# A change to a kernel

A Trainium2 kernel in raw Bass. Each change is traced through the code before it is run; then its result is given, and at the end why.

## The kernel

This version passes the check below. Parts that the changes do not touch are left out, as marked.

~~~python
import concourse.bass as bass
from concourse import mybir
from contextlib import ExitStack
ALU = mybir.AluOpType
ACT = mybir.ActivationFunctionType
AX = mybir.AxisListType
F32 = mybir.dt.float32
F32R = mybir.dt.float32r
I32 = mybir.dt.int32
F16 = mybir.dt.float16
P = 128
H = 512
KC = H // P
NB = 4
S = 512
TT = S // P
NT = NB * TT
TOK = NB * S
T = 64
CT = (NB + 1) * T
NH, HD = 16, 32
PAIRS = NH // 2
E = 8
I = 1024
TOPK = 2
GU = 4
DH = 2
PW = 4 * 512
IC = I // P
MAXT = TOK * TOPK // P + E - 1
V_ORDER = (3, 0, 1, 2)
SLOTT = MAXT + 3
EPS = 1e-5
INV_SCALE = float(HD) ** -0.5
CLIP = 50.0 / INV_SCALE
NEG_BIG = -3.0e38
HW = H + E
def flamingo_gated_block(nc, x, ctx_t, mask, w_attn, b_cols, b_rows, gates, gate_t, w_exp, out):
    st = ExitStack()
    with st:
        def sb(name, shape, dt=F32, scope=st):
            return scope.enter_context(nc.sbuf_tensor(name, shape, dt))
        def sem(name):
            return st.enter_context(nc.semaphore(name))
        bank = [st.enter_context(nc.psum_tensor(f"bank{i}", [P, 512], F32)) for i in range(8)]
        h_dram = nc.dram_tensor("h_rows", [TOK + P, HW], F32).ap()
# ... lines 47 to 71 left out
        pa = ExitStack()
        o_un = sb("o_un", [P, KC, S], F32, pa)
        sc = sb("sc", [P, 2, S], F32, pa)
# ... lines 75 to 86 left out
        q_hi = sb("q_hi", [P, KC, S], F32R, pa)
        q_lo = sb("q_lo", [P, KC, S], F32R, pa)
# ... lines 89 to 97 left out
        v_all = sb("v_all", [P, NB + 1, H], F32, pa)
        kbd_hi = sb("kbd_hi", [P, KC, P], F32R, pa)
        kbd_lo = sb("kbd_lo", [P, KC, P], F32R, pa)
        vbd_hi = sb("vbd_hi", [P, KC, 2, 4, HD], F32R, pa)
        vbd_lo = sb("vbd_lo", [P, KC, 2, 4, HD], F32R, pa)
        hsel = sb("hsel", [P, P + NH], F32R, pa)
        bsel = sb("bsel", [NH, KC, 4, HD], F32R, pa)
        den = sb("den", [NH, S], F32, pa)
        rden = sb("rden", [NH, S], F32, pa)
        r_hi = sb("r_hi", [NH, S], F32R, pa)
        r_lo = sb("r_lo", [NH, S], F32R, pa)
        xs = sb("xs", [P, TT, H], F32, pa)
        hs = sb("hs", [P, TT, H], F32, pa)
        rows = sb("rows", [P, 4, H], F32, pa)
        o_n = sb("o_n", [P, 2, S], F32, pa)
        bcol = sb("bcol", [P, 2, KC], F32, pa)
        lim = sb("lim", [P, NB], F32, pa)
# ... lines 115 to 132 left out
        raw = sb("raw", [P, GU + DH, PW], F32, pe_)
# ... lines 134 to 173 left out
        base = sb("base", [P, E], F32, pr)
# ... lines 175 to 183 left out
        def f32(ap):
            return ap.bitcast(F32)
        wload = [sem(f"attn_weights{w}_loaded") for w in range(4)]
        cload, xload, rload, crload, setup = (sem(n) for n in
            ("constants_loaded", "x_loaded", "residual_loaded", "context_loaded", "pool_setup"))
# ... lines 189 to 196 left out
        q_mm, q_h, q_l = sem("q_product"), sem("q_hi_done"), sem("q_lo_done")
        s_mm, s_clip, s_exp, e_h, e_l = (sem(n) for n in
            ("scores_product", "scores_clipped", "exp_done", "exp_hi_done", "exp_lo_done"))
        pair_mm, o_ev, den_c, den_r, r_h, r_l, r_mm, o_nd, o_h, o_l = (sem(n) for n in
            ("pair_product", "context_copied", "sums_copied", "sums_inverted", "inverse_hi", "inverse_lo",
             "inverse_spread", "context_normalised", "o_hi_done", "o_lo_done"))
# ... lines 203 to 220 left out
        def product3(eng, psum, a_hi, a_lo, b_hi, b_lo, n=KC, first=True, last=True):
            for k in range(n):
                for j, (a, b) in enumerate(((a_hi, b_hi), (a_hi, b_lo), (a_lo, b_hi))):
                    mm = eng.matmul(psum, a(k), b(k), start=(first and k == 0 and j == 0),
                                    stop=(last and k == n - 1 and j == 2))
            return mm
        weight_halves = ((wk_hi[:, :, :], wk_lo[:, :, :]), (wv_hi[:, :, :], wv_lo[:, :, :]),
                         (w_hi[:, 0, :, :], w_lo[:, 0, :, :]), (w_hi[:, 1, :, :], w_lo[:, 1, :, :]))
        def h_bank(t, tail):
            return bank[t % 2 + (4 if tail and t >= 2 else 0)]
        def v_heads(n, q, g):
            v = v_all[g * T:g * T + T, bass.ds(n + 1 - g, 1), :].rearrange("p o (m a d) -> p (o m) a d", m=KC, a=4)
            return v[:, :, 2 * q + g, :]
        def plain(eng):
            eng.wait_ge(wload[0], 16)
        @block.sync
        def _(sp):
            sp.sem_inc(x1_store, 16 * TT)
            sp.sem_inc(h_store, 16 * TT)
            sp.dma_start(c_raw[:, :, :], ctx_t).then_inc(crload, 16)
            for w in range(2):
                sp.dma_start(raw[:, w, :], w_attn[w]).then_inc(wload[w], 16)
            sp.dma_start(xs[:, :, :], x_b[0]).then_inc(xload, 16)
            for w in range(2, 4):
                sp.dma_start(raw[:, w, :], w_attn[w]).then_inc(wload[w], 16)
            sp.wait_ge(w_lo_done, 4)
            def stores(n):
                for t in range(TT):
                    sp.wait_ge(x1_done, n * TT + t + 1)
                    sp.dma_start(out_rows[n * TT + t], xr[:, t, :]).then_inc(x1_store, 16)
                    sp.wait_ge(h_done, n * TT + t + 1)
                    sp.dma_start(h_rows[n * TT + t], dh[:, t, :]).then_inc(h_store, 16)
            def batch(b, back, front):
                if front:
                    sp.wait_ge(hs_done, b * TT + TT)
                    sp.dma_start(xs[:, :, :], x_b[b + 1]).then_inc(xload, 16)
                if back:
                    stores(b - 1)
                sp.wait_ge(x1_store, (b + 1) * 16 * TT)
                sp.dma_start(xr[:, :, :], x_b[b]).then_inc(rload, 16)
            batch(0, False, True)
            with sp.Fori(1, NB - 1) as b:
                batch(b, True, True)
            batch(NB - 1, True, False)
            sp.wait_ge(o_nd, NT)
            sp.wait_ge(e_l, NB * PAIRS)
            for p in range(2):
                sp.dma_start(raw[:, p, :], w_exp[0, p]).then_inc(raw_in[p], 16)
            sp.wait_ge(d_mm, NT)
            for p in range(2, GU):
                sp.dma_start(raw[:, p, :], w_exp[0, p]).then_inc(raw_in[p], 16)
            stores(NB - 1)
            sp.wait_ge(x1_store, 16 * (NT + TT))
            sp.wait_ge(h_store, 16 * (NT + TT))
            sp.wait_ge(lg_done, TT + NT)
            for p in range(GU, GU + DH):
                sp.dma_start(raw[:, p, :], w_exp[0, p]).then_inc(raw_in[p], 16)
            sp.wait_ge(cw_ready, 1)
            sp.dma_start(h_cw, cw[:, :, :]).then_inc(cw_store, 16)
            sp.wait_ge(gath, 16)
            with sp.Fori(1, E) as e:
                for p in range(GU):
                    sp.wait_ge(gu_split, (e - 1) * GU + p + 1)
                    sp.dma_start(raw[:, p, :], w_exp[e, p]).then_inc(raw_in[p], 16)
                for p in range(DH):
                    sp.wait_ge(dn_split, (e - 1) * DH + p + 1)
                    sp.dma_start(raw[:, GU + p, :], w_exp[e, GU + p]).then_inc(raw_in[GU + p], 16)
        @block.vector
        def _(dve):
# ... lines 290 to 292 left out
            dve.wait_ge(c_h, 1)
            dve.tensor_tensor(c_lo[:, :, :], c_raw[:, :, :], f32(c_hi[:, :, :]), ALU.subtract).then_inc(c_l, 1)
            def split_weight(w):
                hi, lo = (a.rearrange("p k n -> p (k n)") for a in weight_halves[w])
                dve.wait_ge(w_hi_done, w + 1)
                dve.tensor_tensor(lo, raw[:, w, :], f32(hi), ALU.subtract).then_inc(w_lo_done, 1)
            def ln_statistics(n, tiles=range(TT)):
                for t in tiles:
                    if t == 0:
                        dve.wait_ge(xload, (n + 1) * 16)
                    bn = dve.bn_stats(st_a[:, t, :], xs[:, t, :])
                if TT - 1 not in tiles:
                    return
                bn.then_inc(ln_stats, 1)
                plain(dve)
                dve.wait_ge(ln_stats, n + 1)
                for t in range(TT):
                    bn = dve.bn_aggr(mv_a[:, t, :], st_a[:, t, :])
                bn.then_inc(ln_mean, 1)
                dve.wait_ge(ln_mean, n + 1)
                dve.tensor_scalar(mn_a[:, :], mv_a[:, :, 0], -1.0, None, ALU.mult)
                dve.tensor_scalar(ve_a[:, :], mv_a[:, :, 1], EPS, None, ALU.add).then_inc(ln_var, 1)
            def x_low(n, k):
                dve.wait_ge(xt_h, n * KC + k + 1)
                dve.tensor_tensor(xt_lo[:, k, :], bank[k % 2][:, :], f32(xt_hi[:, k, :]),
                                  ALU.subtract).then_inc(xt_l, 1)
            def q_low(n, m):
                dve.wait_ge(q_h, n * KC + m + 1)
                dve.scalar_tensor_tensor(out=q_lo[:, m, :], in0=bank[2 + m % 2][:, :], scalar=bcol[:, 0, m:m + 1],
                                         in1=f32(q_hi[:, m, :]), op0=ALU.add, op1=ALU.subtract).then_inc(q_l, 1)
            def k_low(n):
                for g in range(4):
                    r = slice(g * HD, g * HD + HD)
                    c = slice((g % 2) * T, (g % 2) * T + T)
                    dve.wait_ge(k_h, n * 4 + g + 1)
                    dve.tensor_tensor(kbd_lo[r, :, c], k_all[r, :, bass.ds(n * T, T)], f32(kbd_hi[r, :, c]),
                                      ALU.subtract).then_inc(k_l, 1)
            def v_low(n):
                for i in range(4):
                    q, g = i // 2, i % 2
                    r = slice(g * T, g * T + T)
                    dve.wait_ge(v_h, n * 4 + i + 1)
                    dve.tensor_tensor(vbd_lo[r, :, q, 2 * q + g, :], v_heads(n, q, g),
                                      f32(vbd_hi[r, :, q, 2 * q + g, :]), ALU.subtract).then_inc(v_l, 1)
            def invert_sums(n):
                dve.wait_ge(den_c, n + 1)
                dve.reciprocal(rden[:, :], den[:, :]).then_inc(den_r, 1)
                dve.wait_ge(den_r, n + 1)
                dve.tensor_scalar(r_hi[:, :], rden[:, :], 1.0, None, ALU.mult).then_inc(r_h, 1)
                dve.wait_ge(r_h, n + 1)
                dve.tensor_tensor(r_lo[:, :], rden[:, :], f32(r_hi[:, :]), ALU.subtract).then_inc(r_l, 1)
            def normalise(n, m):
                dve.wait_ge(r_mm, n * KC + m + 1)
                dve.wait_ge(o_ev, n * KC + m + 1)
                if m >= 2:
                    dve.wait_ge(o_l, n * KC + m - 1)
                dve.tensor_tensor(o_n[:, m % 2, :], bank[m % 2][:, :], o_un[:, m, :], ALU.mult).then_inc(o_nd, 1)
            def update_and_residual(n, u, r):
                if r is not None:
# ... lines 352 to 354 left out
                    dve.scalar_tensor_tensor(out=xr[:, r, :], in0=dh[:, r, :], scalar=rs[:, r:r + 1],
                                             in1=xr[:, r, :], op0=ALU.mult, op1=ALU.add).then_inc(x1_done, 1)
                    dve.wait_ge(x1_done, n * TT + r + 1)
                    dve.bn_stats(st6h[:, r, :], xr[:, r, :]).then_inc(hstats, 1)
                if u is not None:
                    dve.wait_ge(h_store, (n + 1) * 16 * TT)
                    dve.wait_ge(d_mm, n * TT + u + 1)
                    dve.scalar_tensor_tensor(out=dh[:, u, :], in0=bank[2 + u % 2][:, :], scalar=tg[:, 2:3],
                                             in1=rows[:, 1, :], op0=ALU.mult, op1=ALU.add).then_inc(d_ready, 1)
                if r is not None:
                    plain(dve)
# ... lines 366 to 370 left out
                if r is not None:
                    dve.wait_ge(hmean, n * TT + r + 1)
                    dve.tensor_scalar(veh[:, r:r + 1], mvh[:, r, 1:2], EPS, None, ALU.add).then_inc(hvar, 1)
                if u is not None:
                    plain(dve)
                    dve.wait_ge(dstats, n * TT + u + 1)
                    dve.bn_aggr(mv[:, u, :], st6[:, u, :]).then_inc(dmean, 1)
                    dve.wait_ge(dmean, n * TT + u + 1)
                    dve.tensor_scalar(ve[:, u:u + 1], mv[:, u, 1:2], EPS, None, ALU.add).then_inc(dvar, 1)
                    dve.scalar_tensor_tensor(out=dh[:, u, :], in0=dh[:, u, :], scalar=mv[:, u, 0:1],
                                             in1=rows[:, 2, :], op0=ALU.subtract, op1=ALU.mult).then_inc(dgam, 1)
            def normalised(n, t):
                dve.wait_ge(hrstd, n * TT + t + 1)
                dve.tensor_scalar(dh[:, t, :], xr[:, t, :], mvh[:, t, 0:1], rsh[:, t:t + 1],
                                  ALU.subtract, ALU.mult).then_inc(h_done, 1)
            def keep_logits(n, t, tail=False):
                dve.wait_ge(lg_mm, n * TT + t + 1)
                dve.tensor_copy(logits_t[:, bass.ds((n * TT + t) * P, P)],
                                h_bank(t, tail)[0:E, 0:P]).then_inc(lg_done, 1)
            def batch(b, back, front):
                for s in range(PAIRS + 1):
                    if s < PAIRS:
                        dve.wait_ge(s_mm, b * PAIRS + s + 1)
                        if s >= 2 or back:
                            dve.wait_ge(s_exp, b * PAIRS + s - 1)
                        dve.tensor_scalar(sc[:, s % 2, :], bank[4 + s % 2][:, :], lim[:, bass.ds(b, 1)], -CLIP,
                                          ALU.min, ALU.max).then_inc(s_clip, 1)
                    if s == 0:
                        if back:
                            normalise(b - 1, 0)
                            normalise(b - 1, 1)
                        q_low(b, 2)
                        if back:
                            v_low(b)
                            normalise(b - 1, 2)
                            normalise(b - 1, 3)
                        q_low(b, 3)
                    if s in (1, 2) and front:
                        ln_statistics(b + 1, range(2 * s - 2, 2 * s))
                    if 4 <= s < 8 and back:
                        normalised(b - 1, s - 4)
                    if s == 4 and front:
                        x_low(b + 1, 0)
                        x_low(b + 1, 1)
                    if 2 <= s < 7 and back:
                        update_and_residual(b - 1, s - 2 if s < 6 else None, s - 3 if s > 2 else None)
                    if s == 4 and front:
                        x_low(b + 1, 2)
                        x_low(b + 1, 3)
                    if s in (6, 7) and front:
                        q_low(b + 1, s - 6)
                    if s >= 6 and back:
                        keep_logits(b - 1, s - 6)
                if front:
                    k_low(b + 1)
                if back:
                    keep_logits(b - 1, 3)
                invert_sums(b)
# ... lines 429 to 432 left out
            dve.tensor_scalar(tg[:, 2:3], gsc[:, 2:3], 0.0, 0.3, ALU.max, ALU.min).then_inc(dset, 1)
            dve.tensor_scalar(lim[:, :], mask_sb[:, :], 0.5, 2.0 * CLIP, ALU.is_gt, ALU.mult).then_inc(dset, 1)
            dve.wait_ge(dset, 2)
            dve.wait_ge(gates_ready, 1)
            dve.tensor_scalar(lim[:, :], lim[:, :], -CLIP, None, ALU.add).then_inc(dset, 1)
            dve.tensor_scalar(rows[:, 1, :], rows[:, 1, :], tg[:, 2:3], None, ALU.mult).then_inc(dset, 1)
            dve.tensor_scalar(rows[:, 2:4, :], rows[:, 2:4, :], tg[:, 0:1], None, ALU.mult).then_inc(dset, 1)
            dve.wait_ge(dset, 5)
            dve.wait_ge(kv_mm, 1)
# ... lines 442 to 445 left out
            def v_bias(i, places):
                dve.wait_ge(kv_mm, i + 2)
                for place in places:
                    dve.tensor_tensor(v_all[:, place, :], bank[2 + (place - 1) % NB][:, :], rows[:, 0, :],
                                      ALU.add).then_inc(kv_sb, 1)
# ... lines 451 to 481 left out
            def split_lo(dst, hi, p, done):
                dve.tensor_tensor(dst.rearrange("p k n -> p (k n)"), raw[:, p, :],
                                  f32(hi.rearrange("p k n -> p (k n)")), ALU.subtract).then_inc(done, 1)
            def first_gu(p):
                dve.wait_ge(gu_hi, p + 1)
                split_lo(g_lo[:, p, :, :], g_hi[:, p, :, :], p, gu_split)
            step = [0]
            def link(ins):
                step[0] += 1
                ins.then_inc(rt, 1)
                dve.wait_ge(rt, step[0])
            def bc(ap):
                return ap.to_broadcast(NE3)
# ... lines 495 to 497 left out
            def choose(c, lg, m):
                link(dve.tensor_reduce(m[:, :, 0], lg, AX.X, ALU.max))
                link(dve.tensor_tensor(eq[:, :, :], lg, bc(m[:, :, :]), ALU.is_equal))
                link(dve.scalar_tensor_tensor(out=tmp3[:, :, :], in0=eq[:, :, :], scalar=-float(E),
                                              in1=iota_e[:, :, :], op0=ALU.mult, op1=ALU.add))
                link(dve.tensor_reduce(i1[:, :, 0], tmp3[:, :, :], AX.X, ALU.min))
                link(dve.tensor_tensor(oh[:, c, :, :], iota_e2[:, :, :], bc(i1[:, :, :]), ALU.is_equal))
# ... lines 505 to 569 left out
            dve.tensor_tensor(gt_lo[:, :, :].rearrange("p k n -> p (k n)"), bank[6][:, :],
                              f32(gt_hi[:, :, :].rearrange("p k n -> p (k n)")), ALU.subtract).then_inc(gt_l, 1)
            first_gu(1)
            first_gu(2)
            first_gu(3)
            used = dve.value_load(n_tiles[0:1, 0:1], min_val=1, max_val=MAXT)
            with dve.Fori(0, used) as g:
# ... lines 577 to 579 left out
                def hidden_lo(p):
                    dve.wait_ge(hd_h, g * GU + p + 1)
                    dve.tensor_tensor(hd_lo[:, 2 * p:2 * p + 2, :].rearrange("p k n -> p (k n)"),
                                      bank[4 + p % 2][:, 0:256],
                                      f32(hd_hi[:, 2 * p:2 * p + 2, :].rearrange("p k n -> p (k n)")),
                                      ALU.subtract).then_inc(hd_l, 1)
                def next_lo(p):
                    dve.wait_ge(gu_hi, expert * GU + GU + p + 1)
                    split_lo(g_lo[:, p, :, :], g_hi[:, p, :, :], p, gu_split)
                def down_lo(p):
                    dve.wait_ge(dn_h, expert * DH + p + 1)
                    split_lo(dn_lo[:, p, :, :], dn_hi[:, p, :, :], GU + p, dn_split)
                with dve.If(first):
                    down_lo(0)
                for p in range(GU):
                    dve.wait_ge(silu_done, g * GU + p + 1)
                    dve.tensor_tensor(hid[:, p, :], silu[:, p, :], bank[p][:, 256:512], ALU.mult).then_inc(hid_done, 1)
                    if p >= 2:
                        hidden_lo(p - 2)
# ... lines 599 to 607 left out
                dve.tensor_tensor(gt_lo[:, :, :].rearrange("p k n -> p (k n)"), bank[6][:, :],
                                  f32(gt_hi[:, :, :].rearrange("p k n -> p (k n)")), ALU.subtract).then_inc(gt_l, 1)
                with dve.If(last):
                    next_lo(2)
                    next_lo(3)
        @block.gpsimd
        def _(pool):
            pool.memset(ident[:, :], 0.0).then_inc(setup, 1)
            pool.wait_ge(setup, 1)
            pool.affine_select(out=ident[:, :], in_=ident[:, :], compare_op=ALU.not_equal, fill=1.0,
                               base=0, pattern=[[-1, P]], channel_multiplier=1).then_inc(setup, 1)
            pool.memset(mhalf[:, :], -0.5).then_inc(setup, 1)
            for tile in (kbd_hi, kbd_lo, vbd_hi, vbd_lo, hsel):
                pool.memset(f32(tile[:]), 0.0).then_inc(setup, 1)
            pool.memset(rden[:, :], 1.0).then_inc(setup, 1)
            pool.wait_ge(setup, 9)
            for g in range(2):
                pool.memset(f32(hsel[g * T:g * T + T, NH - 2 + g:NH - 1 + g]), 1.0).then_inc(setup, 1)
            pool.affine_select(out=bsel[:, :, :, :], in_=rden[:, :].rearrange("p (m a d) -> p m a d", m=KC, a=4),
                               compare_op=ALU.is_equal,
                               fill=0.0, base=0, pattern=[[-4, KC], [-1, 4], [0, HD]],
                               channel_multiplier=1).then_inc(setup, 1)
            pool.dma_start(out_rows[NT], f32(kbd_hi[:, :, :]).rearrange("p k n -> p (k n)")).then_inc(pad_store, 16)
            pool.dma_start(h_rows[NT], f32(kbd_hi[:, :, :]).rearrange("p k n -> p (k n)")).then_inc(pad_store, 16)
            pool.dma_start(pad_cw, f32(kbd_hi[:, 0, 0:E])).then_inc(pad_store, 16)
            def ln_inverse(n):
                pool.wait_ge(ln_var, n + 1)
                pool.tensor_tensor(rs_a[:, :], ve_a[:, :], mhalf[:, :], ALU.pow).then_inc(ln_rstd, 1)
                pool.wait_ge(ln_rstd, n + 1)
                pool.tensor_tensor(nm_a[:, :], mn_a[:, :], rs_a[:, :], ALU.mult).then_inc(ln_bias, 1)
            def o_low(n, m):
                pool.wait_ge(o_h, n * KC + m + 1)
                pool.tensor_tensor(o_lo[:, m, :], o_n[:, m % 2, :], f32(o_hi[:, m, :]), ALU.subtract).then_inc(o_l, 1)
            def add_beta(n, t):
                pool.wait_ge(rload, (n + 1) * 16)
                pool.tensor_tensor(xr[:, t, :], xr[:, t, :], rows[:, 3, :], ALU.add).then_inc(xb_done, 1)
            def inverse_delta(n, t):
                pool.wait_ge(dvar, n * TT + t + 1)
                pool.tensor_tensor(rs[:, t:t + 1], ve[:, t:t + 1], mhalf[:, 0:1], ALU.pow).then_inc(drstd, 1)
            def inverse_h(n, t):
                pool.wait_ge(hvar, n * TT + t + 1)
                pool.tensor_tensor(rsh[:, t:t + 1], veh[:, t:t + 1], mhalf[:, 0:1], ALU.pow).then_inc(hrstd, 1)
            def batch(b, back, front):
                for s in range(PAIRS + 1):
                    if s < PAIRS:
                        pool.wait_ge(e_h, b * PAIRS + s + 1)
                        pool.tensor_tensor(ex_lo[:, s % 2, :], ex[:, s % 2, :], f32(ex_hi[:, s % 2, :]),
                                           ALU.subtract).then_inc(e_l, 1)
                    if s == 0 and back:
                        for m in range(KC):
                            o_low(b - 1, m)
                    if s == 2 and front:
                        ln_inverse(b + 1)
                    if 2 <= s < 6 and back:
                        inverse_delta(b - 1, s - 2)
                    if 3 <= s < 7 and back:
                        inverse_h(b - 1, s - 3)
                    if 1 <= s < 5 and back:
                        add_beta(b - 1, s - 1)
            pool.wait_ge(setup, 12)
            ln_inverse(0)
            def pattern(ap, pat, base_, cm):
                pool.iota(ap, pattern=pat, base=base_, channel_multiplier=cm,
                          allow_small_or_imprecise_dtypes=True).then_inc(rt_pool, 1)
            pattern(iota_e[:, :, :], [[0, NT], [1, E]], -E, 0)
            pattern(iota_e2[:, :, :], [[0, NT], [1, E]], -2 * E, 0)
# ... lines 674 to 682 left out
            pool.affine_select(out=upper[:, :], in_=upper[:, :], compare_op=ALU.is_gt, fill=0.0,
                               base=0, pattern=[[1, P]], channel_multiplier=-1).then_inc(rt_pool, 1)
            pool.affine_select(out=tri[:, :, :], in_=tri[:, :, :], compare_op=ALU.is_ge, fill=0.0,
                               base=0, pattern=[[1, E], [-1, E]], channel_multiplier=0).then_inc(rt_pool, 1)
            pool.wait_ge(dset, 5)
            batch(0, False, True)
# ... lines 689 to 699 left out
            for c in range(TOPK):
                pool.tensor_tensor(tok_tile[:, c, :, :], oh_tile[:, c, :, :],
                                   tok1[:, :].unsqueeze(2).to_broadcast([P, NT, SLOTT]), ALU.mult).then_inc(rt_pool, 1)
            pool.wait_ge(slots, 1)
            pool.wait_ge(h_store, 16 * (NT + TT))
            pool.wait_ge(cw_store, 16)
            pool.wait_ge(pad_store, 48)
            def gather():
                pool.indirect_dma_start(out=xg[:, 0:HW], out_offset=None, in_=h_dram[:, :],
                                        in_offset=bass.IndirectOffsetOnAxis(ap=g_idx[:, 0:1], axis=0)
                                        ).then_inc(gath, 16)
# ... lines 711 to 745 left out
        def _(act):
# ... lines 747 to 754 left out
            def split_weight(w):
                act.wait_ge(wload[w], 16)
                hi = weight_halves[w][0].rearrange("p k n -> p (k n)")
                act.activation(hi, raw[:, w, :], ACT.Copy).then_inc(w_hi_done, 1)
            def normalise_x(n, tiles=range(TT)):
                act.wait_ge(ln_bias, n + 1)
                for t in tiles:
                    act.activation(hs[:, t, :], xs[:, t, :], ACT.Identity, scale=rs_a[:, t:t + 1],
                                   bias=nm_a[:, t:t + 1]).then_inc(hs_done, 1)
            def x_high(n, chunks=range(KC)):
                for k in chunks:
                    act.wait_ge(xt_tr, n * KC + k + 1)
                    act.activation(xt_hi[:, k, :], bank[k % 2][:, :], ACT.Copy).then_inc(xt_h, 1)
            def q_high(n, m):
                act.wait_ge(q_mm, n * KC + m + 1)
                act.activation(q_hi[:, m, :], bank[2 + m % 2][:, :], ACT.Identity,
                               bias=bcol[:, 0, m:m + 1]).then_inc(q_h, 1)
            def k_high(n):
                for g in range(4):
                    r = slice(g * HD, g * HD + HD)
                    act.activation(kbd_hi[r, :, (g % 2) * T:(g % 2) * T + T], k_all[r, :, bass.ds(n * T, T)],
                                   ACT.Copy).then_inc(k_h, 1)
            def v_high(n):
                for i in range(4):
                    q, g = i // 2, i % 2
                    act.activation(vbd_hi[g * T:g * T + T, :, q, 2 * q + g, :], v_heads(n, q, g),
                                   ACT.Copy).then_inc(v_h, 1)
            def o_high(n, m):
                act.wait_ge(o_nd, n * KC + m + 1)
                act.activation(o_hi[:, m, :], o_n[:, m % 2, :], ACT.Copy).then_inc(o_h, 1)
            def h_copy(n, t, tail=False):
                act.wait_ge(h_tr, n * TT + t + 1)
                if tail and t >= 2:
                    act.wait_ge(lg_mm, n * TT + t - 1)
                act.activation(ht[:, t % 2, :, :].rearrange("p k n -> p (k n)"), h_bank(t, tail)[:, :],
                               ACT.Copy).then_inc(h_ev, 1)
            def batch(b, back, front):
                for s in range(PAIRS + 1):
                    if s == 0:
                        q_high(b, 2)
                    if s < PAIRS:
                        act.wait_ge(s_clip, b * PAIRS + s + 1)
                        if s >= 2 or back:
                            act.wait_ge(e_l, b * PAIRS + s - 1)
                        act.activation(ex[:, s % 2, :], sc[:, s % 2, :], ACT.Exp, scale=INV_SCALE).then_inc(s_exp, 1)
                        act.wait_ge(s_exp, b * PAIRS + s + 1)
                        if s >= 2 or back:
                            act.wait_ge(pair_mm, b * PAIRS + s - 1)
                        act.activation(ex_hi[:, s % 2, :], ex[:, s % 2, :], ACT.Copy).then_inc(e_h, 1)
                    if s == 0:
                        if back:
                            o_high(b - 1, 0)
                            o_high(b - 1, 1)
                        q_high(b, 3)
                        if back:
                            o_high(b - 1, 2)
                            o_high(b - 1, 3)
                    if s == 3 and front:
                        normalise_x(b + 1)
                    if s == 4 and front:
                        x_high(b + 1)
                    if s in (6, 7) and front:
                        q_high(b + 1, s - 6)
                    if s == PAIRS and front:
                        act.wait_ge(s_mm, b * PAIRS + PAIRS)
                        k_high(b + 1)
                    if s >= 5 and back:
                        h_copy(b - 1, s - 5)
                    if s >= 2 and s % 2 == 0:
                        act.wait_ge(pair_mm, b * PAIRS + s)
                        if s == PAIRS:
                            act.activation(den[:, :], bank[7][0:NH, :], ACT.Copy, scale=1.0 + 1e-8).then_inc(den_c, 1)
                        act.activation(o_un[:, s // 2 - 1, :], bank[6][:, :], ACT.Copy).then_inc(o_ev, 1)
                    if s == PAIRS and front:
                        v_high(b + 1)
            split_weight(0)
            split_weight(1)
            act.wait_ge(cload, 80)
            act.activation(tg[:, 0:2], gsc[:, 0:2], ACT.Tanh).then_inc(gates_ready, 1)
            normalise_x(0)
            x_high(0, range(0, 2))
            split_weight(2)
            x_high(0, range(2, KC))
            act.wait_ge(setup, 12)
            act.wait_ge(pad_store, 48)
            act.wait_ge(kv_sb, 5)
            k_high(0)
            v_high(0)
            q_high(0, 0)
            q_high(0, 1)
# ... lines 845 to 851 left out
            def split_hi(dst, p, done):
                act.activation(dst.rearrange("p k n -> p (k n)"), raw[:, p, :], ACT.Copy).then_inc(done, 1)
            def first_gu(p):
                act.wait_ge(raw_in[p], 16)
                split_hi(g_hi[:, p, :, :], p, gu_hi)
# ... lines 857 to 879 left out
                def hidden_hi(p):
                    act.wait_ge(hd_tr, g * GU + p + 1)
                    act.activation(hd_hi[:, 2 * p:2 * p + 2, :].rearrange("p k n -> p (k n)"),
                                   bank[4 + p % 2][:, 0:256], ACT.Copy).then_inc(hd_h, 1)
                def next_hi(p):
                    act.wait_ge(raw_in[p], expert * 16 + 32)
                    split_hi(g_hi[:, p, :, :], p, gu_hi)
                def down_hi(p):
                    act.wait_ge(raw_in[GU + p], expert * 16 + 16)
                    split_hi(dn_hi[:, p, :, :], GU + p, dn_h)
# ... lines 890 to 914 left out
                act.wait_ge(y_ready, g + 2)
                act.wait_ge(w_next, g + 2)
                act.activation(w_cur[:, :], w_nxt[:, :], ACT.Copy).then_inc(w_moved, 1)
        @block.tensor
        def _(pe):
            pe.sem_inc(y_ready, 1)
            pe.wait_ge(setup, 12)
            def x_transposes(n, chunks=range(KC)):
                pe.wait_ge(hs_done, n * TT + TT)
                for k in chunks:
                    if k >= 2:
                        pe.wait_ge(xt_l, n * KC + k - 1)
                    for t in range(TT):
                        tr = pe.transpose(bank[k % 2][:, t * P:(t + 1) * P], hs[:, t, k * P:(k + 1) * P], ident[:, :])
                    tr.then_inc(xt_tr, 1)
            def q_product(n, m):
                if m == 0:
                    pe.wait_ge(xt_l, n * KC + KC)
                product3(pe, bank[2 + m % 2][:, :],
                         lambda k: w_hi[:, 0, k, m * P:(m + 1) * P], lambda k: w_lo[:, 0, k, m * P:(m + 1) * P],
                         lambda k: xt_hi[:, k, :], lambda k: xt_lo[:, k, :]).then_inc(q_mm, 1)
            def scores(b, s):
                m, r = s // 2, slice((s % 2) * 64, (s % 2) * 64 + 64)
                pe.wait_ge(q_l, b * KC + m + 1)
                if s == 0:
                    pe.wait_ge(k_l, b * 4 + 4)
                if s >= 2:
                    pe.wait_ge(s_clip, b * PAIRS + s - 1)
                product3(pe, bank[4 + s % 2][:, :], lambda k: kbd_hi[r, m, :], lambda k: kbd_lo[r, m, :],
                         lambda k: q_hi[r, m, :], lambda k: q_lo[r, m, :], n=1).then_inc(s_mm, 1)
            def pv(b, s, back):
                m, j = s // 2, s % 2
                pe.wait_ge(e_l, b * PAIRS + s + 1)
                if s == 0:
                    pe.wait_ge(v_l, b * 4 + 4)
                if j == 0 and (m >= 1 or back):
                    pe.wait_ge(o_ev, b * KC + m)
                if s == 0 and back:
                    pe.wait_ge(den_c, b)
                product3(pe, bank[6][:, :],
                         lambda k: vbd_hi[:, m, j, :, :].rearrange("p a d -> p (a d)"),
                         lambda k: vbd_lo[:, m, j, :, :].rearrange("p a d -> p (a d)"),
                         lambda k: ex_hi[:, j, :], lambda k: ex_lo[:, j, :], n=1, first=(j == 0), last=(j == 1))
                at = NH - 2 - 2 * s
                for a, e_ in enumerate((ex_hi, ex_lo)):
                    mm = pe.matmul(bank[7][:, :], hsel[:, at:at + P], e_[:, j, :],
                                   start=(s == 0 and a == 0), stop=(s == PAIRS - 1 and a == 1))
                mm.then_inc(pair_mm, 1)
            def spread(n, m):
                if m == 0:
                    pe.wait_ge(r_l, n + 1)
                    pe.wait_ge(lg_done, n * TT + TT)
                if m >= 2:
                    pe.wait_ge(o_nd, n * KC + m - 1)
                for a, r_ in enumerate((r_hi, r_lo)):
                    mm = pe.matmul(bank[m % 2][:, :], bsel[:, m, :, :].rearrange("p a d -> p (a d)"), r_[:, :],
                                   start=(a == 0), stop=(a == 1))
                mm.then_inc(r_mm, 1)
            def o_product(n, t):
                if t >= 2:
                    pe.wait_ge(d_ready, n * TT + t - 1)
                for k in range(KC):
                    if t == 0:
                        pe.wait_ge(o_l, n * KC + k + 1)
                    mm = product3(pe, bank[2 + t % 2][:, :],
                                  lambda _: o_hi[:, k, t * P:(t + 1) * P], lambda _: o_lo[:, k, t * P:(t + 1) * P],
                                  lambda _: w_hi[:, 1, k, :], lambda _: w_lo[:, 1, k, :],
                                  n=1, first=(k == 0), last=(k == KC - 1))
                mm.then_inc(d_mm, 1)
            def h_transposes(n, t, tail=False):
                pe.wait_ge(h_done, n * TT + t + 1)
                if t >= 2 and not tail:
                    pe.wait_ge(lg_done, n * TT + TT + t - 1)
                for k in range(KC):
                    tr = pe.transpose(h_bank(t, tail)[:, k * P:(k + 1) * P], dh[:, t, k * P:(k + 1) * P], ident[:, :])
                tr.then_inc(h_tr, 1)
            def logits_by_token(tiles):
                for t in tiles:
                    pe.wait_ge(lg_done, TT + t + 1)
                    tr = pe.transpose(bank[3][:, t * E:(t + 1) * E], logits_t[:, t * P:(t + 1) * P], ident[0:E, 0:E])
                return tr
            def router(n, t, tail=False):
                pe.wait_ge(h_ev, n * TT + t + 1)
                for k in range(KC):
                    mm = pe.matmul(h_bank(t, tail)[0:E, 0:P], gate_w[:, k, :], ht[:, t % 2, k, :],
                                   start=(k == 0), stop=(k == KC - 1))
                mm.then_inc(lg_mm, 1)
            def batch(b, back, front):
                for s in range(PAIRS + 1):
                    if s < PAIRS:
                        scores(b, s)
                    if s == 0:
                        pe.wait_ge(q_l, b * KC + 1)
                        q_product(b, 2)
                        if back:
                            spread(b - 1, 0)
                            spread(b - 1, 1)
                        pe.wait_ge(q_l, b * KC + 2)
                        q_product(b, 3)
                        if back:
                            spread(b - 1, 2)
                            spread(b - 1, 3)
                    if s == 4:
                        pv(b, s - 1, back)
                    if s == 4 and front:
                        x_transposes(b + 1, range(0, 2))
                    if 2 <= s < 6 and back:
                        if s == 2:
                            pe.wait_ge(q_l, b * KC + 3)
                        if s == 3:
                            pe.wait_ge(q_l, b * KC + 4)
                        o_product(b - 1, s - 2)
                    if s == 4 and front:
                        x_transposes(b + 1, range(2, KC))
                    if s in (6, 7) and front:
                        if back:
                            pe.wait_ge(d_ready, b * TT + s - 7)
                        q_product(b + 1, s - 6)
                    if s >= 6 and back:
                        router(b - 1, s - 6)
                    if s in (5, 6) and back:
                        if front:
                            pe.wait_ge(xt_l, b * KC + KC + s - 2)
                        else:
                            pe.wait_ge(lg_done, b * TT)
                    if s >= 5 and back:
                        h_transposes(b - 1, s - 5)
                    if s >= 1 and s != 4:
                        pv(b, s - 1, back)
                if back:
                    router(b - 1, 3)
            pe.wait_ge(c_l, 1)
            pe.wait_ge(w_lo_done, 1)
            for m in range(KC):
                mm = product3(pe, bank[6 + m // 2][:, (m % 2) * NB * T:(m % 2 + 1) * NB * T],
                              lambda k: wk_hi[:, k, m * P:(m + 1) * P], lambda k: wk_lo[:, k, m * P:(m + 1) * P],
                              lambda k: c_hi[:, k, 0:NB * T], lambda k: c_lo[:, k, 0:NB * T])
            mm.then_inc(kv_mm, 1)
            pe.wait_ge(w_lo_done, 2)
            for i, n in enumerate(V_ORDER):
                two = slice(n * T, n * T + 2 * T)
                product3(pe, bank[2 + n][:, :], lambda k: c_hi[:, k, two], lambda k: c_lo[:, k, two],
                         lambda k: wv_hi[:, k, :], lambda k: wv_lo[:, k, :]).then_inc(kv_mm, 1)
                if i < 2:
                    x_transposes(0, range(2 * i, 2 * i + 2))
# ... lines 1060 to 1086 left out
            for s in range(1, NT + 1):
                mm = pe.matmul(bank[0][:, s * E:width], ones[:, :], selv[:, 0:width - s * E],
                               start=False, stop=(s == NT), skip_group_check=True)
            mm.then_inc(rt_pe, 1)
            for c in range(TOPK):
                pe.wait_ge(rt_pool, 13 + c)
# ... lines 1093 to 1098 left out
            def slot_rows(n):
                pe.wait_ge(gath, n * 16 + 16)
                for k in range(KC):
                    tr = pe.transpose(bank[6][:, k * P:(k + 1) * P], xg[:, k * P:(k + 1) * P], ident[:, :])
                tr.then_inc(gt_tr, 1)
# ... lines 1104 to 1107 left out
                def hidden_t(p):
                    pe.wait_ge(hid_done, g * GU + p + 1)
                    pe.wait_ge(hd_l, g * GU + p + 1)
                    for c in range(2):
                        tr = pe.transpose(bank[4 + p % 2][:, c * P:(c + 1) * P], hid[:, p, c * P:(c + 1) * P], ident[:, :])
                    tr.then_inc(hd_tr, 1)
                def down(c):
                    if c % 2 == 0:
                        pe.wait_ge(hd_l, g * GU + c // 2 + 3)
                    if c % 4 == 0:
                        pe.wait_ge(dn_split, expert * DH + c // 4 + 1)
                    if c == 0:
                        pe.wait_ge(y_ready, g + 1)
                    mm = product3(pe, bank[7][:, :], lambda k: hd_hi[:, c, :], lambda k: hd_lo[:, c, :],
                                  lambda k: dn_hi[:, c // 4, c % 4, :], lambda k: dn_lo[:, c // 4, c % 4, :],
                                  n=1, first=(c == 0), last=(c == IC - 1))
                    if c == IC - 1:
                        mm.then_inc(y_mm, 1)
# ... lines 1126 to 1142 left out
def kernel(x, ctx_2048, mask_BxS2_ik0, g_xattn, g_ffn, L0_xattn_Wq, L0_xattn_bq, L0_xattn_Wk, L0_xattn_bk,
# ... lines 1144 to 1148 left out
    def c(a):
        return np.ascontiguousarray(np.asarray(a))
    def by_rows(w):
        return np.asarray(w).T.reshape(-1, P, w.shape[0]).transpose(1, 0, 2)
    mask = np.tile(np.asarray(mask_BxS2_ik0).T, (2, 1))
# ... lines 1154 to 1166 left out
    for name, a in ins.items():
        arrays[f"in_{name}"] = c(a)
        aps[name] = nc.dram_tensor(f"in_{name}", a.shape, mybir.dt.from_np(a.dtype), kind="ExternalInput").ap()
    out = nc.dram_tensor("out_rows", [TOK + P, H], F32, kind="ExternalOutput").ap()
# ... lines 1171 to 1174 left out
~~~

## The check

Each version is built for the chip and then run in the instruction-level simulator with its race detector on. The run must end, and the outputs must be finite and agree with the reference within bounds. A version can fail by a data race, a semaphore race, a deadlock, NaN or inf, wrong values, a read of memory that it has not written, or a refusal by the build. The simulator fills memory that was never written with NaN and refuses most reads of bytes that still belong to an earlier tile. The race detector takes semaphore waits and drains, with what follows from them, as order. Queue order serves between TensorE's matmuls and transposes, except in the row-tile case below; on another engine it does not order a compute instruction's write after an earlier compute instruction's read, whatever the distance. It also counts as data races, when nothing orders them, two engines on one PSUM bank and 32-partition quadrant, reads included; two matmuls from different row tiles of one tiling mode into one bank and quadrant; and two Pool instructions in which different Q7 cores both read or both write the same 16 partitions, the cores being counted from each operand's start partition. A wait on an engine's compute instruction covers its earlier compute instructions. Most reads of SBUF or PSUM bytes last written under another tensor's name are refused, padding included.

## Change 1, to the kernel above

~~~diff
--- before.py
+++ after.py
@@ -35,6 +35,7 @@
 CLIP = 50.0 / INV_SCALE
 NEG_BIG = -3.0e38
 HW = H + E
+LO_ROW = 32
 def flamingo_gated_block(nc, x, ctx_t, mask, w_attn, b_cols, b_rows, gates, gate_t, w_exp, out):
     st = ExitStack()
     with st:
@@ -101,11 +102,10 @@
         vbd_hi = sb("vbd_hi", [P, KC, 2, 4, HD], F32R, pa)
         vbd_lo = sb("vbd_lo", [P, KC, 2, 4, HD], F32R, pa)
         hsel = sb("hsel", [P, P + NH], F32R, pa)
-        bsel = sb("bsel", [NH, KC, 4, HD], F32R, pa)
+        bsel = sb("bsel", [P, KC, 4, HD], F32R, pa)
         den = sb("den", [NH, S], F32, pa)
         rden = sb("rden", [NH, S], F32, pa)
-        r_hi = sb("r_hi", [NH, S], F32R, pa)
-        r_lo = sb("r_lo", [NH, S], F32R, pa)
+        r_two = sb("r_two", [P, S], F32R, pa)
         xs = sb("xs", [P, TT, H], F32, pa)
         hs = sb("hs", [P, TT, H], F32, pa)
         rows = sb("rows", [P, 4, H], F32, pa)
@@ -338,9 +338,10 @@
                 dve.wait_ge(den_c, n + 1)
                 dve.reciprocal(rden[:, :], den[:, :]).then_inc(den_r, 1)
                 dve.wait_ge(den_r, n + 1)
-                dve.tensor_scalar(r_hi[:, :], rden[:, :], 1.0, None, ALU.mult).then_inc(r_h, 1)
+                dve.tensor_scalar(r_two[0:NH, :], rden[:, :], 1.0, None, ALU.mult).then_inc(r_h, 1)
                 dve.wait_ge(r_h, n + 1)
-                dve.tensor_tensor(r_lo[:, :], rden[:, :], f32(r_hi[:, :]), ALU.subtract).then_inc(r_l, 1)
+                dve.tensor_tensor(r_two[LO_ROW:LO_ROW + NH, :], rden[:, :], f32(r_two[0:NH, :]),
+                                  ALU.subtract).then_inc(r_l, 1)
             def normalise(n, m):
                 dve.wait_ge(r_mm, n * KC + m + 1)
                 dve.wait_ge(o_ev, n * KC + m + 1)
@@ -396,15 +397,13 @@
                         dve.tensor_scalar(sc[:, s % 2, :], bank[4 + s % 2][:, :], lim[:, bass.ds(b, 1)], -CLIP,
                                           ALU.min, ALU.max).then_inc(s_clip, 1)
                     if s == 0:
-                        if back:
-                            normalise(b - 1, 0)
-                            normalise(b - 1, 1)
                         q_low(b, 2)
                         if back:
                             v_low(b)
-                            normalise(b - 1, 2)
-                            normalise(b - 1, 3)
                         q_low(b, 3)
+                    if s < 2 and back:
+                        normalise(b - 1, 2 * s)
+                        normalise(b - 1, 2 * s + 1)
                     if s in (1, 2) and front:
                         ln_statistics(b + 1, range(2 * s - 2, 2 * s))
                     if 4 <= s < 8 and back:
@@ -617,16 +616,18 @@
             pool.affine_select(out=ident[:, :], in_=ident[:, :], compare_op=ALU.not_equal, fill=1.0,
                                base=0, pattern=[[-1, P]], channel_multiplier=1).then_inc(setup, 1)
             pool.memset(mhalf[:, :], -0.5).then_inc(setup, 1)
-            for tile in (kbd_hi, kbd_lo, vbd_hi, vbd_lo, hsel):
+            for tile in (kbd_hi, kbd_lo, vbd_hi, vbd_lo, hsel, bsel, r_two):
                 pool.memset(f32(tile[:]), 0.0).then_inc(setup, 1)
-            pool.memset(rden[:, :], 1.0).then_inc(setup, 1)
-            pool.wait_ge(setup, 9)
+            pool.memset(sc[0:LO_ROW + NH, 0, :], 1.0).then_inc(setup, 1)
+            pool.wait_ge(setup, 11)
             for g in range(2):
                 pool.memset(f32(hsel[g * T:g * T + T, NH - 2 + g:NH - 1 + g]), 1.0).then_inc(setup, 1)
-            pool.affine_select(out=bsel[:, :, :, :], in_=rden[:, :].rearrange("p (m a d) -> p m a d", m=KC, a=4),
-                               compare_op=ALU.is_equal,
-                               fill=0.0, base=0, pattern=[[-4, KC], [-1, 4], [0, HD]],
-                               channel_multiplier=1).then_inc(setup, 1)
+            for row in (0, LO_ROW):
+                pool.affine_select(out=bsel[row:row + NH, :, :, :],
+                                   in_=sc[row:row + NH, 0, :].rearrange("p (m a d) -> p m a d", m=KC, a=4),
+                                   compare_op=ALU.is_equal,
+                                   fill=0.0, base=0, pattern=[[-4, KC], [-1, 4], [0, HD]],
+                                   channel_multiplier=1).then_inc(setup, 1)
             pool.dma_start(out_rows[NT], f32(kbd_hi[:, :, :]).rearrange("p k n -> p (k n)")).then_inc(pad_store, 16)
             pool.dma_start(h_rows[NT], f32(kbd_hi[:, :, :]).rearrange("p k n -> p (k n)")).then_inc(pad_store, 16)
             pool.dma_start(pad_cw, f32(kbd_hi[:, 0, 0:E])).then_inc(pad_store, 16)
@@ -653,9 +654,9 @@
                         pool.wait_ge(e_h, b * PAIRS + s + 1)
                         pool.tensor_tensor(ex_lo[:, s % 2, :], ex[:, s % 2, :], f32(ex_hi[:, s % 2, :]),
                                            ALU.subtract).then_inc(e_l, 1)
-                    if s == 0 and back:
-                        for m in range(KC):
-                            o_low(b - 1, m)
+                    if s < 2 and back:
+                        o_low(b - 1, 2 * s)
+                        o_low(b - 1, 2 * s + 1)
                     if s == 2 and front:
                         ln_inverse(b + 1)
                     if 2 <= s < 6 and back:
@@ -664,7 +665,7 @@
                         inverse_h(b - 1, s - 3)
                     if 1 <= s < 5 and back:
                         add_beta(b - 1, s - 1)
-            pool.wait_ge(setup, 12)
+            pool.wait_ge(setup, 15)
             ln_inverse(0)
             def pattern(ap, pat, base_, cm):
                 pool.iota(ap, pattern=pat, base=base_, channel_multiplier=cm,
@@ -802,13 +803,10 @@
                             act.wait_ge(pair_mm, b * PAIRS + s - 1)
                         act.activation(ex_hi[:, s % 2, :], ex[:, s % 2, :], ACT.Copy).then_inc(e_h, 1)
                     if s == 0:
-                        if back:
-                            o_high(b - 1, 0)
-                            o_high(b - 1, 1)
                         q_high(b, 3)
-                        if back:
-                            o_high(b - 1, 2)
-                            o_high(b - 1, 3)
+                    if s < 2 and back:
+                        o_high(b - 1, 2 * s)
+                        o_high(b - 1, 2 * s + 1)
                     if s == 3 and front:
                         normalise_x(b + 1)
                     if s == 4 and front:
@@ -835,7 +833,7 @@
             x_high(0, range(0, 2))
             split_weight(2)
             x_high(0, range(2, KC))
-            act.wait_ge(setup, 12)
+            act.wait_ge(setup, 15)
             act.wait_ge(pad_store, 48)
             act.wait_ge(kv_sb, 5)
             k_high(0)
@@ -918,7 +916,7 @@
         @block.tensor
         def _(pe):
             pe.sem_inc(y_ready, 1)
-            pe.wait_ge(setup, 12)
+            pe.wait_ge(setup, 15)
             def x_transposes(n, chunks=range(KC)):
                 pe.wait_ge(hs_done, n * TT + TT)
                 for k in chunks:
@@ -933,15 +931,18 @@
                 product3(pe, bank[2 + m % 2][:, :],
                          lambda k: w_hi[:, 0, k, m * P:(m + 1) * P], lambda k: w_lo[:, 0, k, m * P:(m + 1) * P],
                          lambda k: xt_hi[:, k, :], lambda k: xt_lo[:, k, :]).then_inc(q_mm, 1)
-            def scores(b, s):
-                m, r = s // 2, slice((s % 2) * 64, (s % 2) * 64 + 64)
+            def scores(b, m):
                 pe.wait_ge(q_l, b * KC + m + 1)
-                if s == 0:
+                if m == 0:
                     pe.wait_ge(k_l, b * 4 + 4)
-                if s >= 2:
-                    pe.wait_ge(s_clip, b * PAIRS + s - 1)
-                product3(pe, bank[4 + s % 2][:, :], lambda k: kbd_hi[r, m, :], lambda k: kbd_lo[r, m, :],
-                         lambda k: q_hi[r, m, :], lambda k: q_lo[r, m, :], n=1).then_inc(s_mm, 1)
+                else:
+                    pe.wait_ge(s_clip, b * PAIRS + 2 * m)
+                for j, (k_, q_) in enumerate(((kbd_hi, q_hi), (kbd_hi, q_lo), (kbd_lo, q_hi))):
+                    for half in range(2):
+                        r = slice(half * 64, half * 64 + 64)
+                        mm = pe.matmul(bank[4 + half][:, :], k_[r, m, :], q_[r, m, :], start=(j == 0), stop=(j == 2))
+                        if j == 2:
+                            mm.then_inc(s_mm, 1)
             def pv(b, s, back):
                 m, j = s // 2, s % 2
                 pe.wait_ge(e_l, b * PAIRS + s + 1)
@@ -966,10 +967,8 @@
                     pe.wait_ge(lg_done, n * TT + TT)
                 if m >= 2:
                     pe.wait_ge(o_nd, n * KC + m - 1)
-                for a, r_ in enumerate((r_hi, r_lo)):
-                    mm = pe.matmul(bank[m % 2][:, :], bsel[:, m, :, :].rearrange("p a d -> p (a d)"), r_[:, :],
-                                   start=(a == 0), stop=(a == 1))
-                mm.then_inc(r_mm, 1)
+                pe.matmul(bank[m % 2][:, :], bsel[:, m, :, :].rearrange("p a d -> p (a d)"), r_two[:, :],
+                          start=True, stop=True).then_inc(r_mm, 1)
             def o_product(n, t):
                 if t >= 2:
                     pe.wait_ge(d_ready, n * TT + t - 1)
@@ -1001,19 +1000,16 @@
                 mm.then_inc(lg_mm, 1)
             def batch(b, back, front):
                 for s in range(PAIRS + 1):
-                    if s < PAIRS:
-                        scores(b, s)
+                    if s < PAIRS and s % 2 == 0:
+                        scores(b, s // 2)
                     if s == 0:
                         pe.wait_ge(q_l, b * KC + 1)
                         q_product(b, 2)
+                        pe.wait_ge(q_l, b * KC + 2)
+                        q_product(b, 3)
                         if back:
                             spread(b - 1, 0)
                             spread(b - 1, 1)
-                        pe.wait_ge(q_l, b * KC + 2)
-                        q_product(b, 3)
-                        if back:
-                            spread(b - 1, 2)
-                            spread(b - 1, 3)
                     if s == 4:
                         pv(b, s - 1, back)
                     if s == 4 and front:
@@ -1041,6 +1037,9 @@
                         h_transposes(b - 1, s - 5)
                     if s >= 1 and s != 4:
                         pv(b, s - 1, back)
+                    if s == 1 and back:
+                        spread(b - 1, 2)
+                        spread(b - 1, 3)
                 if back:
                     router(b - 1, 3)
             pe.wait_ge(c_l, 1)
~~~

### Trace

1. Hunks in order.
 - `LO_ROW = 32` is new.
 - `bsel` grows to P partitions; `r_hi` and `r_lo` become `r_two` [P, S].
 - `invert_sums` writes rows 0:16 and 32:48 of `r_two`.
 - DVE `batch`: normalise 2 and 3 move to s=1, and 0 and 1 move after `q_low(b, 3)`.
 - Pool setup: memsets of `bsel` and `r_two`, a memset of `sc[0:48, 0, :]` in place of `rden`, and two affine_selects; `setup` waits become 11 and 15.
 - Pool `o_low` and ACT `o_high` are split over s=0 and s=1.
 - `setup` becomes 15 in ACT and PE.
 - `scores(b, m)` does both halves, banks 4 and 5, with two `s_mm` increments.
 - `spread` is one K=128 matmul; 2 and 3 move after `pv(b, 0)`.

2. `setup` counts. ident memset 1, affine 2, mhalf 3, seven tiles 10, `sc` 11, matching `wait_ge(setup, 11)`. Two hsel memsets make 13 and two affine_selects make 15. Every printed wait agrees.

3. Are the Q7 cores ordered for rows 32:48? Counted from the operand's start, the second affine_select uses core 0 on partitions that core 2 cleared in `bsel` and set in `sc`. `wait_ge(setup, 11)` lies between, so this closes.

4. Operands of `spread`. `r_two` rows 16:32 and 48:128 hold zeros from the memset. Rows 0:16 and 32:48 are written before `r_l`, and PE waits `r_l >= n + 1`. Both `bsel` blocks carry the selection pattern if the channel index counts from the operand's start; the Trainium skill does not say. The DVE subtract has both inputs in quadrant 0 and its output in quadrant 1; the "held" rule describes such a change of quadrant, which delays but does not forbid. `rden` is now first written by the reciprocal, before its reads.

5. `scores` in batch 0. m=0 writes banks 4 and 5 after `k_l >= 4`. Bank 5 earlier held a V product (`bank[2 + n]`, n=3, first in V_ORDER). `k_high(0)` follows `kv_sb >= 5`, and `k_low` follows `k_h`. PE therefore comes after the early bank-5 `v_bias`, as far as the printed lines show. m=1 waits `s_clip >= 2`, m=2 waits 4, m=3 waits 6: both preceding clips. For b=1, m=0, `k_l >= 8` follows DVE's clip 7 of batch 0.

6. Can the two adjacent `s_mm` increments swap? Half 0 is row tile 0 and half 1 is row tile 64; they go to different banks, so there is no row-tile conflict. DVE's wait for `b*8 + 1` needs half 0 first. The Trainium skill's TensorE page says matmuls end in program order even across tiles, and puts the increment on the matmul. The check's exception for row tiles leaves a small doubt.

7. Deadlock check, middle batch b=1.
 - PE s=0: scores, q_product 2 and 3, spread 0 and 1.
 - DVE s=0: clip 0, q_low 2, v_low, q_low 3, normalise 0 and 1. ACT does `q_high(b, 3)` before `o_high` 0 and 1.
 - PE s=1: `pv(b, 0)` needs `e_l >= 9`, which Pool gives before `o_low` 0 and 1. Then spread 2 needs `o_nd >= 1` and spread 3 needs `o_nd >= 2`, both from s=0.
 - DVE s=1: clip 1 has `s_mm >= 10` already, then normalise 2 with `o_l >= 1` and normalise 3 with `o_l >= 2`.
 - PE s=2 needs `s_clip >= 10`, given before normalise 2. s=4 needs 12 and s=6 needs 14; DVE clips 3 and 5 need `s_mm` 12 and 14, given at PE s=2 and s=4.
 No cycle appears. Banks 0 and 1 are free for `x_transposes`, since `o_product` waited all four `o_l`. With b=3, `front` false, the later calls drop out, and PE waits `lg_done >= b * TT` in place of `xt_l`.

8. The new scratch. `pool.memset(sc[0:LO_ROW + NH, 0, :], 1.0)` runs at kernel start, with only `setup >= 1` waited before it. The old scratch was `rden`. Do other bytes live where `sc` lies? `sc` is the second printed tensor of `pa`, at offset 8 KiB after `o_un` (4 * 512 * 4 = 8192 bytes). `raw` is in scope `pe_`, 6 slots of 8 KiB, 48 KiB in all. The lines that close `pa` and open `pe_` are left out.

9. Can `raw` lie beside `pa`? The printed `pa` tensors sum to about 89 KiB. In use during the same phase are also `w_hi`/`w_lo` 32, `xt` 16, `o_hi`/`o_lo` 16, `ex` with its halves 12, and `xr` and `dh` 16, among others. That is about 180 KiB against about 208 KiB usable. An extra 48 KiB cannot fit, so `raw` must share bytes with attention tensors.

10. Which ones? The SP waits before refilling `raw` fit the order of `pa`. Slots 0 and 1 wait `o_nd >= NT` and `e_l >= NB * PAIRS`, the last uses of `o_un` (8 KiB) and of `ex`. `sc` (4 KiB) followed by a 4 KiB `ex` fills slot 1. Slots 2 and 3 wait `d_mm`, the last read of `o_hi` and `o_lo`; slots 4 and 5 wait the stores from `xr` and `dh`. `raw` has no other user that needs these waits. So `raw[:, 1, 0:1024]` is inferred to be `sc`.

11. Follow it at kernel start. SP issues `sp.dma_start(raw[:, w, :], w_attn[w]).then_inc(wload[w], 16)` for w=0, 1 with no wait on `setup`. Pool writes `sc[0:48, 0, :]`, bytes 8192 to 10239, the start of `raw[0:48, 1, :]`, and then reads it in both affine_selects. Pool waits on no `wload` before this memset and the selects, and SP waits nothing from Pool before this load. ACT's `split_weight(1)` reads the same bytes after `wload[1]` only. Write against write and write against read are both unordered. The old `rden` lay far beyond the first 48 KiB, and the old first write of `sc`, clip 0, came after PE's products and hence after the split.

12. Consequences by order: if the memset lands last, V weights become 1.0 or the read is refused by name; if the DMA lands last, `bsel` takes weights. On either schedule the pair of accesses is unordered, so the race is met first.

13. Forecast: the `s_mm` order and the reordering look sound. The scratch in `sc` collides with the attention weight load into `raw`, giving a data race at startup. The overlay is deduced from the space sum and SP's waits, as the allocation lines are left out. A refused read under another name is the second candidate.

Verdict before the run: it fails with a data race (chance of passing: 10 in 100).

### Result

The version failed with a data race.

~~~text
RaceCondition: Single-core race (core 0)
WRITE(raw) without proper synchronization with prior op WRITE(sc) which is Pool instruction #16, but this WRITE is only synchronized with Pool instructions through #4. The current op is SDMA packets on HWDGE queue of SP (qSPDynamicHW) engines 0,1,2,3,4,5,6,7,8,9,10,11,12,13,14,15 (#2 on engine 0).
Prior Instruction I-1308 :  PL Memset out=[dt.float32@sc_set:[[1024, 48], [1, 512]]] mode=Const constant=1065353216  update:S[pool_setup]++1
Current Instruction I-56 :  SP DMACopy out=[dt.float32@raw_set+2048:[[12288, 128], [1, 2048]]] in=[dt.float32@in_w_attn_set+262144:[[2048, 128], [1, 2048]]] queue=qSPDynamicHW mode=Copy oob_is_err=True cce_op=AluOpType.bypass single_packet=False ant_dge_precooked=True  update:S[attn_weights1_loaded]+=16
~~~

## Trying a fix

Step 11 already finds it: Pool #16 is the `sc` memset on 48 partitions, and the unordered write is SP's `attn_weights1_loaded` load of `raw` slot 1, whose `+2048` floats are 8192 bytes. The scratch must leave `sc`; `rden`, the former scratch, can hold 48 rows.

~~~diff
--- before.py
+++ after.py
@@ -105,5 +105,5 @@
         bsel = sb("bsel", [P, KC, 4, HD], F32R, pa)
         den = sb("den", [NH, S], F32, pa)
-        rden = sb("rden", [NH, S], F32, pa)
+        rden = sb("rden", [P, S], F32, pa)
         r_two = sb("r_two", [P, S], F32R, pa)
         xs = sb("xs", [P, TT, H], F32, pa)
@@ -337,9 +337,9 @@
             def invert_sums(n):
                 dve.wait_ge(den_c, n + 1)
-                dve.reciprocal(rden[:, :], den[:, :]).then_inc(den_r, 1)
+                dve.reciprocal(rden[0:NH, :], den[:, :]).then_inc(den_r, 1)
                 dve.wait_ge(den_r, n + 1)
-                dve.tensor_scalar(r_two[0:NH, :], rden[:, :], 1.0, None, ALU.mult).then_inc(r_h, 1)
+                dve.tensor_scalar(r_two[0:NH, :], rden[0:NH, :], 1.0, None, ALU.mult).then_inc(r_h, 1)
                 dve.wait_ge(r_h, n + 1)
-                dve.tensor_tensor(r_two[LO_ROW:LO_ROW + NH, :], rden[:, :], f32(r_two[0:NH, :]),
+                dve.tensor_tensor(r_two[LO_ROW:LO_ROW + NH, :], rden[0:NH, :], f32(r_two[0:NH, :]),
                                   ALU.subtract).then_inc(r_l, 1)
             def normalise(n, m):
@@ -619,5 +619,5 @@
             for tile in (kbd_hi, kbd_lo, vbd_hi, vbd_lo, hsel, bsel, r_two):
                 pool.memset(f32(tile[:]), 0.0).then_inc(setup, 1)
-            pool.memset(sc[0:LO_ROW + NH, 0, :], 1.0).then_inc(setup, 1)
+            pool.memset(rden[0:LO_ROW + NH, :], 1.0).then_inc(setup, 1)
             pool.wait_ge(setup, 11)
             for g in range(2):
@@ -625,5 +625,5 @@
             for row in (0, LO_ROW):
                 pool.affine_select(out=bsel[row:row + NH, :, :, :],
-                                   in_=sc[row:row + NH, 0, :].rearrange("p (m a d) -> p m a d", m=KC, a=4),
+                                   in_=rden[row:row + NH, :].rearrange("p (m a d) -> p m a d", m=KC, a=4),
                                    compare_op=ALU.is_equal,
                                    fill=0.0, base=0, pattern=[[-4, KC], [-1, 4], [0, HD]],
~~~

The printed tensors ahead of `rden` already exceed the 48 KiB of `raw`, and the kernel before the change used `rden` as scratch at startup. Its bytes are reserved on all partitions, so `[P, S]` takes no more space, and the `setup` counts stay 11 and 15. ACT's wait for 15 orders the selects before the reciprocal through `den_c`. Two risks hidden so far are the adjacent `s_mm` increments from two row tiles and the moved normalisation. Chance of passing: 80 in 100.

The patched version failed with a data race.

~~~text
RaceCondition: Serialization hazard (Pool instruction with Q7 core 2 writing SBUF partitions 32-47 then Pool instruction with Q7 core 0 writing SBUF partitions 32-47): the earlier instruction is Pool instruction #17 and engine Pool is only synchronized with Pool instructions through #16 when the current instruction issues; two Q7 cores both reading, or both writing, the same 16 SBUF partitions at the same time can corrupt data and hang the Pool engine (seen on trn2 hardware). Make the Pool engine wait for the earlier instruction's completion before it issues the current one.
Earlier instruction:
I-1310 :  PL Memset wait:S[pool_setup]>=11 out=[dt.float32@hsel_set+14:[[144, 64], [1, 1]]] mode=Const constant=1065353216  update:S[pool_setup]++1
Current instruction:
[cut]
~~~

### A second try, on top of the first

The race between `raw` and `sc` no longer shows; a second fault, which it hid, now does. The earlier instruction, I-1310, is Pool #17: the `hsel` memset for g=0, `[0:64]` at column 14, where core 2 writes partitions 32-47. The current instruction is cut; by the lines after it, core 0 writing 32-47 fits only the select with row = 32, since cores count from `bsel[32:48]`. `setup >= 11` covers Pool only through #16, the `rden` memset. Step 3 missed that the `hsel` memsets come after that wait. The change's second select set this off. The two memsets bring `setup` to 13, so a wait for 13 before the loop orders both. The selects both use core 0 on separate partitions, and `setup >= 15` precedes `ln_inverse(0)`.

~~~diff
--- before.py
+++ after.py
@@ -623,4 +623,5 @@
             for g in range(2):
                 pool.memset(f32(hsel[g * T:g * T + T, NH - 2 + g:NH - 1 + g]), 1.0).then_inc(setup, 1)
+            pool.wait_ge(setup, 13)
             for row in (0, LO_ROW):
                 pool.affine_select(out=bsel[row:row + NH, :, :, :],
~~~

At `setup >= 13` both `hsel` memsets have completed, so no Pool write by core 2 is open when the second select starts. Only earlier Pool instructions raise `setup`, so the wait cannot deadlock, and the final count stays 15. What remains is what the startup faults may still hide: the adjacent `s_mm` increments from two row tiles and the moved `normalise` and `spread` calls, both of which trace as ordered. Chance of passing: 82 in 100.

The patched version passed the check.

The run confirms that `rden` on 48 rows leaves `raw` alone and that the wait closes the Pool hazard; the patched version was not run on a chip. It cures both faults. The first select needs no such wait, since it uses core 0 on partitions 0-15, and the second needs only the `hsel` memset with g = 0 to have completed, so the wait orders slightly more than it must. The `s_mm` order and the moved `normalise` and `spread` calls stay as the change made them; no run tested them alone.

## Why change 1 failed

Two rules of the check decide the case. Accesses by an engine and a DMA, or by two engines, to the same bytes, at least one of them a write, need an order made by semaphore waits or drains, whatever names the tensors carry. And two Pool instructions in which different Q7 cores both read or both write the same 16 partitions need such an order too, whatever tensors they write, the cores being counted from each operand's start.

Before the change, the scratch was `rden`, with at least 54 KiB of printed tensors ahead of it, past the 48 KiB of `raw`; and the one select into `bsel` started at partition 0, so core 0 wrote only partitions that core 0 had written.

A chip could be harmed by the first fault: engine and DMA accesses have no order without a semaphore wait or an explicit drain. Depending on timing, `bsel` could be built from weights, or weights in partitions 0 to 47 could become 1.0 (not run). The second hazard is real on trn2 too, as its message says.

The trace in hindsight. The forecast was right, for the right cause; step 11 decided it.

Step 3 is false where "`wait_ge(setup, 11)` lies between, so this closes". That wait covers the earlier clears, but not the `hsel` memset with g = 0, issued after it. The first try kept the `setup` counts at 11 and 15 and did not foresee it.

Steps 9 and 10 rested on left-out shapes; the message confirms that `sc` meets slot 1, but not where `ex` lies.

To carry over. When setup code borrows another tensor as scratch, check which other tensor shares those bytes and whether every early access to them, loads included, is ordered before or after the borrower's. Where Pool operands start at different partitions, check reads against reads and writes against writes for every earlier Pool instruction that no wait yet covers, not only those on the same tensor.
